# A change to a kernel

A Trainium2 kernel in Tile. Each change is traced through the code before it is run; then its result is given, and at the end why.

## The inputs

The reference program's inputs, by name, type and shape:

~~~text
x: float32 [8, 256, 512]
ctx_2048: float32 [8, 256, 512]
mask_1x1xSxS2_fc1: float32 [1, 1, 256, 256]
mask_Bx1xSxS2_ff1: float32 [8, 1, 256, 256]
L0_xattn_w_q: float32 [512, 512]
L0_xattn_w_k: float32 [512, 512]
L0_xattn_w_v: float32 [512, 512]
L0_xattn_w_o: float32 [512, 512]
L0_xattn_alpha: float32 []
L1_xattn_Wqkv0: float32 [3072, 256]
L1_xattn_Wqkv1: float32 [3072, 256]
L1_xattn_Winj0: float32 [3072, 256]
L1_xattn_Winj1: float32 [3072, 256]
L1_xattn_Wo: float32 [256, 1024]
L1_xattn_bo: float32 [256]
L1_xattn_r_w_bias: float32 [16, 64]
L2_xattn_ln1_s: float32 [512]
L2_xattn_ln1_b: float32 [512]
L2_xattn_w_qkv: float32 [512, 1536]
L2_xattn_b_qkv: float32 [1536]
L2_xattn_w_ao: float32 [512, 512]
L2_xattn_b_ao: float32 [512]
L2_xattn_ln2_s: float32 [512]
L2_xattn_ln2_b: float32 [512]
L2_xattn_w_q: float32 [512, 512]
L2_xattn_b_q: float32 [512]
L2_xattn_w_kv: float32 [512, 1024]
L2_xattn_b_kv: float32 [1024]
L2_xattn_w_co: float32 [512, 512]
L2_xattn_b_co: float32 [512]
L2_xattn_ln3_s: float32 [512]
L2_xattn_ln3_b: float32 [512]
L2_xattn_w1: float32 [512, 2048]
L2_xattn_b1: float32 [2048]
L2_xattn_w2: float32 [2048, 512]
L2_xattn_b2: float32 [512]
L3_xattn_ln1_w: float32 [512]
L3_xattn_ln1_b: float32 [512]
L3_xattn_ln2_w: float32 [512]
L3_xattn_ln2_b: float32 [512]
L3_xattn_maa_x: float32 [512]
L3_xattn_maa_w1: float32 [512, 160]
L3_xattn_maa_w2: float32 [5, 32, 512]
L3_xattn_maa_stack: float32 [1, 5, 512]
L3_xattn_time_decay: float32 [512]
L3_xattn_td_w1: float32 [512, 64]
L3_xattn_td_w2: float32 [64, 512]
L3_xattn_u: float32 [32, 16, 1]
L3_xattn_Wr: float32 [512, 512]
L3_xattn_Wk: float32 [512, 512]
L3_xattn_Wv: float32 [512, 512]
L3_xattn_Wg: float32 [512, 512]
L3_xattn_Wo: float32 [512, 512]
L3_xattn_gn_w: float32 [512]
L3_xattn_gn_b: float32 [512]
L3_xattn_ffn_maa_k: float32 [512]
L3_xattn_ffn_maa_r: float32 [512]
L3_xattn_Wfk: float32 [512, 512]
L3_xattn_Wfr: float32 [512, 512]
L3_xattn_Wfv: float32 [512, 512]
~~~

## The kernel

This version passes the check below. Parts that the changes do not touch are left out, as marked.

~~~python
import math
from contextlib import ExitStack
from itertools import chain
import numpy as _np
import concourse.bass as bass
import concourse.tile as tile
from concourse import mybir
from concourse._compat import with_exitstack
from concourse.masks import make_identity
F32 = mybir.dt.float32
F32R = mybir.dt.float32r
AF = mybir.ActivationFunctionType
# ... lines 13 to 16 left out
P = 128
SH = 256
H = 512
# ... lines 20 to 45 left out
def layer0(k, B, ident, xn, xT, cT, wq, wk, wv, woT, alpha, zout):
    tc, nc = k.tc, k.nc
    scale = 1.0 / math.sqrt(H)
    with ExitStack() as ctx:
# ... lines 50 to 55 left out
        with tc.tile_pool(name="l0s", bufs=2, reuse_waits="tile") as sp:
            for (a, b, dh, dl) in ((wk, wq, MTh, MTl), (wv, woT, WVh, WVl)):
                hl = []
                for nm, src in (("a", a), ("b", b)):
# ... lines 60 to 65 left out
                    hl.append((h_, l_))
# ... lines 67 to 75 left out
        for bp in range(B // 2):
# ... lines 77 to 124 left out
                xr = s2.tile([P, 2, H], F32, name="xr")
# ... lines 126 to 133 left out
def layer1(k, B, ident, z, u, w, woT, bo, rwb, zout):
    tc, nc = k.tc, k.nc
    NP = 8
    NU = (B // 2) * NP
    ET = mybir.EngineType
    with ExitStack() as ctx:
        E = ctx.enter_context
# ... lines 141 to 146 left out
        with tc.tile_pool(name="l1zz", bufs=1, reuse_waits="tile") as zzp:
# ... lines 148 to 155 left out
        xp = pool(name="l1x", bufs=2)
# ... lines 157 to 199 left out
        def gemm(un, t, i, part):
# ... lines 201 to 214 left out
            if i == 0:
                if t == 0:
                    d["X1"], d["X2"] = xp.tile([P, 2, 2, 512], F32R, tag="X1", name="X1"), X2s[un % 2]
                elif t == 1:
                    d["K1"], d["K2"] = xp.tile([P, 2, 2, 512], F32R, tag="K1", name="K1"), K2s[un % 2]
# ... lines 220 to 242 left out
            posts.append((act, rest if t < 2 else None))
        def turn_v(un, bb):
# ... lines 245 to 248 left out
            v = d["V", bb] = vp.tile([P, 4, P], F32, tag="V", name="V")
            posts.append((lambda: nc.scalar.copy(v, ps), None))
# ... lines 251 to 271 left out
                d["P", s // 2] = ppl.tile([P, 2, 512], F32, tag="P", name="Pt")
# ... lines 273 to 278 left out
        def pv(un, g):
# ... lines 280 to 284 left out
            for h in range(2):
                nc.tensor.matmul(pav[h * 64:h * 64 + 64], d["V", bb][:, j, h * 64:h * 64 + 64], Pt[:, h], start=(j == 0), stop=(j == 3))
# ... lines 287 to 293 left out
            if j == 3:
                av = d["av", bb] = ap_.tile([P, 512], F32, tag="av", name="av", bufs=3)
                posts.append((lambda: nc.scalar.copy(av, pav), None))
# ... lines 297 to 302 left out
        def sums(un):
# ... lines 304 to 316 left out
            posts.append((spread, None))
# ... lines 318 to 335 left out
            D = ppl.tile([P, 2, 512], F32, tag="P", name="D")
# ... lines 337 to 352 left out
        def outproj(un, bb, ot):
# ... lines 354 to 358 left out
            posts.append((lambda: nc.vector.tensor_tensor(acc[:, ot, bb], acc[:, ot, bb], po, ALU.add), None))
        def centre(bp, bb):
# ... lines 361 to 373 left out
            posts.append((None, post))
        def variance(bp, bb):
# ... lines 376 to 382 left out
            posts.append((None, lambda: nc.vector.tensor_copy(d["va"][:, 4 * bb:4 * bb + 4], ps)))
# ... lines 384 to 392 left out
        def normed(bp, bb):
# ... lines 394 to 401 left out
            posts.append((None, post))
# ... lines 403 to 416 left out
        for un in range(-1, NU + 1):
            cur, nxt, prv = 0 <= un < NU, un + 1 < NU, un >= 1
            end, last = un == NU, un == NU - 1
            bp = (un - 2) // NP
            done = un >= 2 and (un - 2) % NP == NP - 1 and not end
            for s in range(16):
                todo, posts = posts, []
                for f, _ in todo:
                    if f:
                        f()
                if s < 7:
                    for _, f in todo:
# ... lines 429 to 454 left out
                if s >= 7:
                    for _, f in todo:
                        if f:
                            f()
                if prv and not end:
# ... lines 460 to 464 left out
                    if s in (9, 12):
                        heads(un - 1, s // 12, "av" if last else "ap")
# ... lines 467 to 498 left out
                if last:
# ... lines 500 to 541 left out
def attention(k, B, ident, xin, xout, wq, wk, wv, wo, bq, bk, bv, bo, lns, lnb, mask, kvT):
# ... lines 543 to 547 left out
    with ExitStack() as ctx:
        E = ctx.enter_context
        sp = E(tc.tile_pool(name="atp", bufs=4, reuse_waits="tile"))
        ip = E(tc.tile_pool(name="ati", bufs=1, reuse_waits="tile"))
        sm = E(tc.tile_pool(name="atm", bufs=4, reuse_waits="tile"))
        cp = E(tc.tile_pool(name="atc", bufs=1, reuse_waits="tile"))
        hl = E(tc.tile_pool(name="ath", bufs=1, reuse_waits="tile"))
        cp2 = E(tc.tile_pool(name="atd", bufs=1, reuse_waits="tile"))
        qp = E(tc.tile_pool(name="atq", bufs=2, reuse_waits="tile"))
        xp = E(tc.tile_pool(name="atx", bufs=2, reuse_waits="tile"))
        pg = E(tc.tile_pool(name="atg", bufs=2, space=PSUM, reuse_waits="tile"))
# ... lines 559 to 563 left out
            xi = d["xi"] = ip.tile([P, 4, H], F32, tag="xi", name="xi")
            for bb in range(2):
                nc.sync.dma_start(xi[:, 2 * bb:2 * bb + 2], xin[2 * bp + bb].rearrange("(t p) e -> p t e", p=P))
        def get_mask(b):
            key = b if mask.shape[0] > 1 else 0
            if key not in masks:
                n = 2 if mask.shape[0] > 1 else 1
                m = xp.tile([P, 2, SH], F32, tag="mk", name="mk", bufs=n)
                nc.sync.dma_start(m, mask[key].rearrange("(t p) j -> p t j", p=P))
                c = xp.tile([P, 2, SH], F32, tag="mc", name="mc", bufs=n)
# ... lines 574 to 588 left out
                tc.add_manual_dep(k.mark[eng], getattr(ins, "ins", ins).name, mybir.DependencyInfo(mybir.DependencyClass.NoSync, mybir.DependencyReason.DATA))
        def weight(name, src):
            h_, l_ = [(cp2 if name == "wv" else cp).tile([P, 4, H], F32R, name=name + e) for e in "hl"]
            s3 = src.rearrange("(c p) n -> p c n", p=P)
            for c0 in (0, 2):
                f = sp.tile([P, 2, H], F32, tag="T", name="wst")
                nc.sync.dma_start(f, s3[:, c0:c0 + 2])
                for c in (c0, c0 + 1):
                    ins = nc.scalar.copy(h_[:, c], f[:, c - c0])
                    if name != "wv":
                        pre("a", ins)
                    k.lo("v" if name == "wv" else "p", l_[:, c], f[:, c - c0], h_[:, c])
            return h_, l_
        W = {}
        def stats(bp, tks):
            d = S[bp]
            if "mv" not in d:
                d["mv"] = sm.tile([P, 4, 2], F32, tag="mv", name="mv", bufs=2)
            for tk in tks:
                st = sm.tile([P, 6], F32, tag="st", name="st")
                for ins in (nc.vector.bn_stats(st, d["xi"][:, tk]), nc.vector.bn_aggr(d["mv"][:, tk], st)):
                    if bp == 0:
                        pre("v", ins)
            if 3 in tks:
                d["sd"] = sm.tile([P, 4], F32, tag="sd", name="sd", bufs=2)
                ins = nc.scalar.activation(d["sd"], d["mv"][:, :, 1], AF.Sqrt, bias=k.eps)
                if bp == 0:
                    pre("a2", ins)
        def norm(bp):
            d = S[bp]
            rd = sm.tile([P, 4], F32, tag="rd", name="rd", bufs=2)
            nc.vector.reciprocal(rd, d["sd"])
            for tk in range(4):
                x = d["xi"][:, tk]
                ins = nc.vector.tensor_scalar(x, x, d["mv"][:, tk, 0:1], rd[:, tk:tk + 1], ALU.subtract, ALU.mult)
                if bp == 0:
                    pre("v2", ins)
                nc.gpsimd.tensor_tensor(x, x, s_, ALU.mult)
                nc.gpsimd.tensor_tensor(x, x, b_, ALU.add)
        def turn(bp, tk):
            d = S[bp]
            if tk == 0:
                d["x"] = [hl.tile([P, 4, 512], F32R, tag=n, name=n) for n in ("xh", "xl")]
                if self_kv:
                    d["kv"] = d["x"]
            ps = pg.tile([P, 4, P], F32, tag="g", name="g")
            for c in range(4):
                nc.tensor.transpose(ps[:, c], d["xi"][:, tk, c * P:c * P + P], ident)
            sl = slice(tk * P, tk * P + P)
            h_, l_ = d["x"][0][:, :, sl], d["x"][1][:, :, sl]
            return lambda: k.hi("a", h_, ps), lambda: k.lo("v", l_, ps, h_)
        def load_kv(bp, c):
            d = S[bp]
            if c == 0:
                d["kv"] = [xp.tile([P, 4, 2, SH], F32R, tag=n, name=n, bufs=1).rearrange("p c b s -> p c (b s)") for n in ("kh", "kl")]
            f = xp.tile([P, 2, SH], F32, tag="kf", name="kf")
            nc.sync.dma_start(f, kvT[2 * bp:2 * bp + 2, c * P:c * P + P].rearrange("b p s -> p b s"))
            return None, lambda: k.split(d["kv"][0][:, c], d["kv"][1][:, c], f.rearrange("p b s -> p (b s)"), "p", "p")
        def qk(bp, t, nm):
            d = S[bp]
            xh, xl = d["x"] if nm == "q" else d["kv"]
            os_ = slice(t * P, t * P + P)
            ps = pg.tile([P, 2, SH], F32, tag="g", name="g")
            k.mm3(ps, [(W[nm][0][:, c, os_], W[nm][1][:, c, os_], xh[:, c], xl[:, c]) for c in range(4)])
            T = d[nm, t] = qp.tile([96, 2, 4, SH], F32R, tag=nm, name=nm)
            bias = q_ if nm == "q" else k_
            r0 = 64 if nm == "q" else 32
            def act():
                for h in range(4):
                    hs = slice(32 * h, 32 * h + 32)
                    nc.scalar.activation(T[0:32, :, h], ps[hs], AF.Identity, bias=bias[hs, t:t + 1])
            def rest():
                for h in range(4):
                    hs = slice(32 * h, 32 * h + 32)
                    nc.vector.scalar_tensor_tensor(T[r0:r0 + 32, :, h], ps[hs], bias[hs, t:t + 1], T[0:32, :, h].bitcast(F32), ALU.add, ALU.subtract)
                for bb in range(2):
                    k.hi("p", T[96 - r0:128 - r0, bb], T[0:32, bb].bitcast(F32))
            return act, rest
        def value(bp, tk):
            d = S[bp]
# ... lines 669 to 675 stand in the diff
            b, r0 = 2 * bp + tk // 2, tk % 2 * P
            sl = slice(tk * P, tk * P + P)
            ps = pg.tile([P, H], F32, tag="g", name="g")
            for c in range(4):
                nc.tensor.matmul(ps, d["av", c][:, sl], W["o"][:, c], start=(c == 0), stop=(c == 3))
            xr = d["xr", tk]
            def post():
                nc.vector.tensor_tensor(xr, xr, ps, ALU.add)
                nc.scalar.dma_start(xout[b, r0:r0 + P], xr)
            return None, post
        def load_xr(bp, tk):
            b, r0 = 2 * bp + tk // 2, tk % 2 * P
            xr = S[bp]["xr", tk] = xp.tile([P, H], F32, tag="xr", name="xr")
            nc.sync.dma_start(xr, xin[b, r0:r0 + P])
            return None, lambda: nc.gpsimd.tensor_tensor(xr, xr, bot, ALU.add)
        def scores(u):
            bp, t, bb, hp = u
            d = S[bp]
            ps = d["S", u] = p_s.tile([P, 2, 2, SH], F32, tag="S", name="S")
            for h2 in range(2):
                for it in range(2):
                    h = 2 * hp + h2
                    nc.tensor.matmul(ps[:, h2, it], d["q", t][:, bb, h, it * P:it * P + P], d["k", t][:, bb, h], start=True, stop=True)
        def soft(u):
            bp, t, bb, hp = u
            d = S[bp]
            m, c = get_mask(2 * bp + bb)
            T = d["T", u] = sp.tile([P, 2, 2, SH], F32, tag="T", name="T")
            nc.vector.tensor_tensor(T, d["S", u], m.unsqueeze(1).broadcast_to((P, 2, 2, SH)), ALU.mult)
            mx = sm.tile([P, 4], F32, tag="mx", name="mx")
            for i in range(4):
                sl = T[:, i // 2, i % 2]
                nc.vector.tensor_tensor_reduce(sl, sl, c[:, i % 2], 1.0, -3.0e38, ALU.add, ALU.max, mx[:, i:i + 1])
            nb = sm.tile([P, 4], F32, tag="nb", name="nb")
            nc.vector.tensor_scalar(nb, mx, -scale, None, ALU.mult)
            sums = d["sums", u] = sm.tile([P, 4], F32, tag="sums", name="sums")
            for i in range(4):
                sl = T[:, i // 2, i % 2]
                nc.scalar.activation(sl, sl, AF.Exp, bias=nb[:, i:i + 1], scale=scale, accum_out=sums[:, i:i + 1])
        def scale_p(u):
            d = S[u[0]]
            r = sm.tile([P, 4], F32, tag="r", name="r")
            nc.vector.reciprocal(r, d["sums", u])
            for i in range(4):
                sl = d["T", u][:, i // 2, i % 2]
                nc.gpsimd.tensor_scalar(sl, sl, r[:, i:i + 1], 1.0, ALU.mult, ALU.mult)
        def flip(u, h2):
            d = S[u[0]]
            Tp = p_a.tile([P, 2, SH], F32, tag="T", name="Tp")
            for jt in range(2):
                for it in range(2):
                    nc.tensor.transpose(Tp[:, jt, it * P:it * P + P], d["T", u][:, h2, it, jt * P:jt * P + P], ident)
            PT = d["PT", u, h2] = xp.tile([P, 2, SH], F32, tag="PT", name="PT", bufs=6)
            nc.scalar.copy(PT, Tp)
        def pv(u):
            bp, t, bb, hp = u
            if hp == 0:
                return
            d = S[bp]
            if bb == 0:
                d["av", t] = xp.tile([P, 512], F32, tag="av", name="av", bufs=6)
            pa = p_a.tile([P, SH], F32, tag="av", name="pa")
            for jt in range(2):
                for h in range(4):
                    o = t * P + 32 * h
                    nc.tensor.matmul(pa[32 * h:32 * h + 32], d["v", 2 * bb + jt][:, o:o + 32], d["PT", (bp, t, bb, h // 2), h % 2][:, jt],
                                     start=(jt == 0), stop=(jt == 1), tile_position=(0, 32 * h))
            nc.scalar.activation(d["av", t][:, bb * SH:bb * SH + SH], pa, AF.Identity, bias=v_[:, t:t + 1])
# ... lines 744 to 750 stand in the diff
                    f()
            if 0 <= n < NS:
                scores(unit(n))
            if 2 < n <= NS + 2:
                flip(unit(n - 3), 0)
            if 0 < n <= NS:
                soft(unit(n - 1))
            if 1 < n <= NS + 1:
                scale_p(unit(n - 2))
            for _, f in posts:
                if f:
                    f()
# ... lines 763 to 779 stand in the diff
                    bot = cp2.tile([P, H], F32, name="bot")
# ... lines 781 to 793 stand in the diff
                    todo.append(outproj(bp, o.index(r)))
            if 2 < n <= NS + 2:
                flip(unit(n - 3), 1)
            if 3 < n <= NS + 3:
                pv(unit(n - 4))
            posts = todo
        for _, f in posts:
            f()
def mlp(k, B, ident, xin, xout, w1, b1, w2, b2, lns, lnb):
    tc, nc = k.tc, k.nc
    NB = B // 2
    with ExitStack() as ctx:
        E = ctx.enter_context
        cp = E(tc.tile_pool(name="mlc", bufs=1, reuse_waits="tile"))
        st = E(tc.tile_pool(name="mlst", bufs=3, reuse_waits="tile"))
        xp = E(tc.tile_pool(name="mlx", bufs=1, reuse_waits="tile"))
        sm = E(tc.tile_pool(name="mlm", bufs=4, reuse_waits="tile"))
        hp = E(tc.tile_pool(name="mlh", bufs=3, reuse_waits="tile"))
        pg = E(tc.tile_pool(name="mlg", bufs=4, space=PSUM, reuse_waits="tile"))
        p_o = E(tc.tile_pool(name="mlo", bufs=1, space=PSUM, reuse_waits="tile"))
        rows = lambda x, bp: x[2 * bp:2 * bp + 2].rearrange("b (t p) e -> p (b t) e", p=P)
        X, W1, W2, q_ = {}, {}, {}, []
        def load(dst, src):
            if q_:
                with tc.issue_after(q_[-1]):
                    ins = nc.sync.dma_start(dst, src)
            else:
                ins = nc.sync.dma_start(dst, src)
            q_.append(getattr(ins, "ins", ins))
        def load_in(bp):
            X["xi"] = xp.tile([P, 4, H], F32, tag="xi", name="xi")
            load(X["xi"], rows(xin, bp))
        def normed(bp):
            ln_rows(k, sm, [X["xi"][:, tk] for tk in range(4)], [X["xi"][:, tk] for tk in range(4)], 4)
        def turn(bp, tk):
            if tk == 0:
                X[bp] = [xp.tile([P, 4, 512], F32R, tag=n, name=n, bufs=2) for n in ("xh", "xl")]
            ps = pg.tile([P, 4, P], F32, tag="g", name="g")
            for c in range(4):
                nc.tensor.transpose(ps[:, c], X["xi"][:, tk, c * P:c * P + P], ident)
            xa = hp.tile([P, 4, P], F32, tag="gl", name="xa", bufs=2)
            for c in range(4):
                nc.scalar.activation(xa[:, c], ps[:, c], AF.Identity, bias=b_[:, c:c + 1], scale=s_[:, c:c + 1])
            k.split(X[bp][0][:, :, tk * P:tk * P + P], X[bp][1][:, :, tk * P:tk * P + P], xa, "p", "v")
        load_in(0)
        s_ = cp.tile([P, 4], F32, name="s_")
        load(s_, lns)
        b_ = cp.tile([P, 4], F32, name="b_")
        load(b_, lnb)
        b1t = cp.tile([P, 16], F32, name="b1t")
        load(b1t, b1)
        def weight1(q):
            W1[q] = [cp.tile([P, 4, 512], F32R, name=f"w1{e}{q}") for e in "hl"]
            for c0 in (0, 2):
                f = st.tile([P, 2, 512], F32, tag="w", name="wst")
                load(f, w1.rearrange("(c p) n -> p c n", p=P)[:, c0:c0 + 2, q * 512:q * 512 + 512])
                for c in (c0, c0 + 1):
                    k.split(W1[q][0][:, c], W1[q][1][:, c], f[:, c - c0], "a", "v")
        def weight2(f0):
            W2[f0] = [cp.tile([P, 2, H], F32R, name=f"w2{e}{f0}") for e in "hl"]
            f = st.tile([P, 2, 512], F32, tag="w", name="wst")
            load(f, w2.rearrange("(c p) n -> p c n", p=P)[:, 2 * f0:2 * f0 + 2])
            for c in range(2):
                k.split(W2[f0][0][:, c], W2[f0][1][:, c], f[:, c], "a", "p")
        weight1(0)
        normed(0)
        for tk in range(4):
            turn(0, tk)
        b2t = cp.tile([P, H], F32, name="b2t")
        load(b2t, b2.broadcast_to((P, H)))
        for bp in range(NB):
            xh, xl = X[bp]
            po = [p_o.tile([P, H], F32, tag=f"o{tk}", name="po") for tk in range(4)]
            def second(f, hh, hl):
                wh, wl = (w[:, f % 2] for w in W2[f // 2])
                for tk in range(4):
                    sl = slice(tk * P, tk * P + P)
                    for q, (a, b) in enumerate(((hh, wh), (hh, wl), (hl, wh))):
                        nc.tensor.matmul(po[tk], a[:, sl], b, start=(f == 0 and q == 0), stop=(f == 15 and q == 2))
            prev = []
            for f in range(16):
# ... lines 875 to 883 left out
                prev.append((f, hh, hl))
# ... lines 885 to 890 left out
                if bp + 1 < NB:
# ... lines 892 to 895 left out
                    elif f in (9, 10, 11, 12):
                        turn(bp + 1, f - 9)
                if f == 6:
                    xr = xp.tile([P, 4, H], F32, tag="xr", name="xr")
# ... lines 900 to 913 left out
def layer3a(k, B, ident, xin, gout, oout, st0, s0, w):
    tc, nc = k.tc, k.nc
    with ExitStack() as ctx:
        E = ctx.enter_context
# ... lines 918 to 923 left out
        xp = E(tc.tile_pool(name="tmx", bufs=2, reuse_waits="tile"))
# ... lines 925 to 930 left out
        def load_x(b):
            xi = xp.tile([P, 2, H], F32, tag="xi", name="xi")
# ... lines 933 to 940 left out
        f = xp.tile([P, 2, H], F32, tag="xi", name="f3")
# ... lines 942 to 954 left out
        def mix(b, j):
# ... lines 956 to 958 left out
            for c2 in range(2):
# ... lines 960 to 964 left out
                out.append(ps)
# ... lines 966 to 986 left out
        def proj(b, r):
# ... lines 988 to 996 left out
                xi, xa = d["xi"], ap_.tile([P, 4, SH], F32, name="xa")
# ... lines 998 to 1004 left out
            elif r == -3:
# ... lines 1006 to 1013 left out
                for q, (o0, n) in enumerate(((0, 128), (128, 32))):
# ... lines 1015 to 1017 left out
                    t = xp.tile([P, SH], F32, tag="t", name="t")
                    nc.scalar.activation(t[:n], ps[:n], AF.Tanh)
                    d["xt"].append(t)
# ... lines 1021 to 1032 left out
            elif r == 1:
# ... lines 1034 to 1036 left out
                later.append((d["vv"].rearrange("(c p) t -> p c t", p=P), d["v"]))
# ... lines 1038 to 1048 left out
            elif r == 5:
# ... lines 1050 to 1053 left out
                d["xw"] = xp.tile([P, SH], F32, tag="t", name="t")
# ... lines 1055 to 1067 left out
            if r in (6, 7):
                if r == 6:
                    d["g"] = xp.tile([P, 4, SH], F32, tag="g", name="g", bufs=1)
                nc.scalar.activation(d["g"][:, 2 * (r - 6):2 * (r - 6) + 2], project(b, "Wg", 4, r - 6), AF.Silu)
                if r == 7:
                    later.append((gout[b].rearrange("(c p) t -> p c t", p=P), d["g"]))
# ... lines 1074 to 1081 left out
        def bonus(b, c):
# ... lines 1083 to 1086 left out
            ruk = xp.tile([P, SH], F32, tag="ruk", name="ruk")
# ... lines 1088 to 1101 left out
        def reduce(b, c, q):
            d = S[b]
            if q == 0:
                d["po", c] = p_o.tile([P, SH], F32, tag="o", name="po")
                cv = d["cv", c] = xp.tile([P, SH], F32, tag="cv", name="cv")
# ... lines 1107 to 1111 left out
            if q == 1:
                for g in range(4):
                    nc.tensor.matmul(po[32 * g:32 * g + 32], pm[:, g], cv, start=False, stop=True, tile_position=(0, 32 * g))
                oT = d["oT", c] = xp.tile([P, SH], F32, tag="oT", name="oT")
                nc.scalar.copy(oT, po)
        def store(b, c):
# ... lines 1118 to 1120 left out
            if c == 0:
                S[b]["on"] = xp.tile([P, 2, H], F32, tag="xi", name="on")
# ... lines 1123 to 1125 left out
            if c == 3:
                later.append((oout[b].rearrange("(t p) e -> p t e", p=P), on))
        unit = lambda n: (n // 8, n % 8 // 2, n % 2)
        E(tc.manual_schedule(engines={mybir.EngineType.Pool, mybir.EngineType.DVE, mybir.EngineType.PE}))
        NS = 8 * B
        for n in range(-14, NS + 3):
            if -4 <= n < NS - 4 and n % 2 == 0:
                load_A(*unit(n + 4)[:2])
            if -2 <= n < NS - 2:
# ... lines 1135 to 1137 left out
            if 0 < n <= NS:
                reduce(*unit(n - 1))
            if 1 < n <= NS + 1 and n % 2 == 1:
                store(*unit(n - 2)[:2])
            if -1 <= n < NS - 1 and n % 2 == 1:
# ... lines 1143 to 1147 left out
            if 0 <= n < NS:
                scan(*unit(n))
def layer3b(k, B, ident, xin, gin, oin, xout, st0, w):
    tc, nc = k.tc, k.nc
    NB = B // 2
    with ExitStack() as ctx:
        E = ctx.enter_context
        pool = lambda **a: E(tc.tile_pool(reuse_waits="tile", **a))
        cp = pool(name="cmc", bufs=1)
        xp = pool(name="cmx", bufs=2)
# ... lines 1158 to 1163 left out
        def load(bp, tk):
            d = S.setdefault(bp, {})
            b, ts_ = 2 * bp + tk // 2, slice(tk % 2 * P, tk % 2 * P + P)
            o = d["o", tk] = xp.tile([P, 32, 16], F32, tag="og", name="og", bufs=3)
            nc.sync.dma_start(o.rearrange("p h j -> p (h j)"), oin[b, ts_])
            gT = d["g", tk] = xp.tile([P, 4, P], F32, tag="gT", name="gT", bufs=3)
            nc.sync.dma_start(gT, gin[b].rearrange("(c p) t -> p c t", p=P)[:, :, ts_])
            if tk == 0:
                d["x1"] = xp.tile([P, 4, H], F32, tag="x1", name="x1")
            nc.sync.dma_start(d["x1"][:, tk], xin[b, ts_])
        for tk in range(2):
# ... lines 1175 to 1184 left out
        def weight(n):
            h_ = wp.tile([P, 4, H], F32R, name=n + "h")
            l_ = wp.tile([P, 4, H], F32R, name=n + "l")
            for c0 in (0, 2):
                f = xp.tile([P, 2, H], F32, tag="wst", name="wst")
# ... lines 1190 to 1195 left out
        def norm(bp, tk):
# ... lines 1197 to 1203 left out
            sq = xp.tile([P, 32, 16], F32, tag="sq", name="sq")
# ... lines 1205 to 1215 left out
            y = d["y", tk] = xp.tile([P, 4, P], F32, tag="y", name="y")
# ... lines 1217 to 1219 left out
        def outp(bp, tk):
# ... lines 1221 to 1223 left out
            if tk == 0:
                d["xa"] = xp.tile([P, 4, 2, SH], F32, tag="xa", name="xa")
# ... lines 1226 to 1229 left out
            xn = xp.tile([P, H], F32, tag="xn", name="xn")
# ... lines 1231 to 1293 left out
        for bp in range(NB):
# ... lines 1295 to 1299 left out
def tile_kernel(ctx, tc, *aps):
    a = dict(zip(_ORDER, aps))
    B = 8
# ... lines 1303 to 1325 left out
def _layouts(i):
# ... lines 1327 to 1334 left out
    B = x.shape[0]
# ... lines 1336 to 1367 left out
def kernel(**inputs):
# ... lines 1369 to 1375 left out
    for name, v in _layouts(inputs).items():
        v = _np.ascontiguousarray(v)
        arrays[f"in_{name}_dram"] = v
        _ORDER.append(name)
        args.append(nc.dram_tensor(f"in_{name}_dram", v.shape, _mybir.dt.from_np(v.dtype), kind="ExternalInput").ap())
    _ORDER.append("out")
    args.append(nc.dram_tensor("out_0_dram", (8, SH, H), F32, kind="ExternalOutput").ap())
# ... lines 1383 to 1386 left out
~~~

## The check

Each version is built for the chip and then run in the instruction-level simulator with its race detector on. The run must end, and the outputs must be finite and agree with the reference within bounds. A version can fail by a data race, a semaphore race, a deadlock, NaN or inf, wrong values, a read of memory that it has not written, or a refusal by the build. The simulator fills memory that was never written with NaN and refuses most reads of bytes that still belong to an earlier tile. Tile gives a tile its slot at its first write; tiles of one tag take their slots in the order in which the code first writes them, while other ready work may be reordered; a deadlock over slots is found when the kernel is built.

## Change 1, to the kernel above

~~~diff
--- before.py
+++ after.py
@@ -669,7 +669,7 @@
             sl = slice(tk * P, tk * P + P)
             ps = pg.tile([P, H], F32, tag="g", name="g")
             k.mm3(ps, [(d["kv"][0][:, c, sl], d["kv"][1][:, c, sl], W["v"][0][:, c], W["v"][1][:, c]) for c in range(4)])
-            V = d["v", tk] = xp.tile([P, H], F32, tag="V", name="V", bufs=6)
+            V = d["v", tk] = xp.tile([P, H], F32, tag="V", name="V", bufs=8)
             return lambda: nc.scalar.copy(V, ps), None
         def outproj(bp, tk):
             d = S[bp]
@@ -744,7 +744,7 @@
         unit = lambda n: (n // 16, n % 16 // 4, n % 4 // 2, n % 2)
         NS = 16 * NB
         posts = []
-        for n in range(-10, NS + 13):
+        for n in range(-12, NS + 13):
             todo = []
             for f, _ in posts:
                 if f:
@@ -763,17 +763,17 @@
             for bp in range(NB):
                 r = n - 16 * bp
                 last = bp == NB - 1
-                if r == -10 and bp > 0:
+                if r == -12 and bp > 0:
                     load_in(bp)
-                if r == -10 and bp == 0:
+                if r == -12 and bp == 0:
                     W["q"] = weight("wq", wq)
                     W["k"] = weight("wk", wk)
                     q_, k_, v_ = col("bq", bq), col("bk", bk), col("bv", bv)
-                if r in (-9, -8):
-                    stats(bp, (0, 1) if r == -9 else (2, 3))
-                if r == -7:
+                if r in (-11, -10):
+                    stats(bp, (0, 1) if r == -11 else (2, 3))
+                if r == -9:
                     norm(bp)
-                if r == -5 and bp == 0:
+                if r == -6 and bp == 0:
                     W["v"] = weight("wv", wv)
                     W["o"] = cp2.tile([P, 4, H], F32, name="wot")
                     nc.sync.dma_start(W["o"], wo.rearrange("(c p) n -> p c n", p=P))
@@ -781,13 +781,13 @@
                     nc.sync.dma_start(bot, bo.broadcast_to((P, H)))
                 if not self_kv and -8 <= r < -4:
                     todo.append(load_kv(bp, r + 8))
-                if r in (-6, -5):
-                    todo += [turn(bp, 2 * (r + 6)), turn(bp, 2 * (r + 6) + 1)]
-                if -4 <= r < 12 and r % 4 < 2:
-                    todo.append(qk(bp, r // 4 + 1, "qk"[r % 4]))
-                if r in (-2, -1, 2, 3):
-                    todo.append(value(bp, {-2: 0, -1: 1, 2: 2, 3: 3}[r]))
-                o = (20, 21, 22, 23) if last else (22, 23, 26, 27)
+                if r in (-8, -6):
+                    todo += [turn(bp, r + 8), turn(bp, r + 9)]
+                if -6 < r < 10 and r % 2:
+                    todo.append(qk(bp, (r + 5) // 4, "kq"[r % 4 // 2]))
+                if r in (-2, 0, 2, 4):
+                    todo.append(value(bp, r // 2 + 1))
+                o = (20, 21, 22, 23) if last else (22, 24, 26, 28)
                 if r + 2 in o:
                     todo.append(load_xr(bp, o.index(r + 2)))
                 if r in o:
~~~

### Trace

1. The diff by hunk.
   - Tag `V` in `xp` (SBUF) goes from `bufs=6` to `bufs=8`.
   - The loop starts at `n = -12` instead of -10.
   - `load_in` and the q/k weights move from r = -10 to -12. `stats` moves to (-11, -10) and `norm` to -9. The `wv`, `wot` and `bot` load moves from -5 to -6.
   - `turn` moves from r = -6, -5 to r = -8, -6, still two per step (tag `g` in PSUM, tags `xh`/`xl` in `hl`).
   - `qk` moves from r%4 in (0, 1) to odd r in -5..9 (tag `g`, tags `q`/`k` in `qp`).
   - `value` moves from -2, -1, 2, 3 to -2, 0, 2, 4.
   - `outproj` for a bp that is not the last moves from 22, 23, 26, 27 to 22, 24, 26, 28, and `load_xr` runs two steps before each.

2. `qk` indices. `(r + 5) // 4` and `"kq"[r % 4 // 2]` give these pairs:
   - r=-5: t0 q (-5%4=3, 3//2=1). r=-3: t0 k.
   - r=-1: t1 q. r=1: t1 k.
   - r=3: t2 q. r=5: t2 k.
   - r=7: t3 q. r=9: t3 k.

   All eight pairs occur once. `scores` uses t at r = 4t..4t+3, and a post runs one step after its `qk`. The tightest is t3 k, with post at r=10 and first use at r=12. Closed.

3. `qp` has `bufs=2`. Does q t2 overwrite q t0 too early? `act` for q t2 runs at the start of r=4, and the last `scores` on t0 was at r=3. q t3 writes at r=8, after t1's last read at 7. The next bp's q t0 is at r'=-5, which is r=11; it writes at r=12, after t2's reads at 8..11. The k tiles come two steps later still. Closed.

4. `V`. `r // 2 + 1` gives tk 0, 1, 2, 3 at r=-2, 0, 2, 4, with copies at -1, 1, 3, 5. `pv(unit(n - 4))` for bb=0, hp=1 first runs at r=5 and needs tk 0, 1. For bb=1 it first runs at r=7 and needs tk 2, 3. The previous bp's V is read until r=19, which is r'=3; eight slots hold both sets. Growth is 2 × 2048 = 4096 bytes per partition; the pool total cannot be formed from the printed lines.

5. Start of the pipeline. Weights at -12, stats at -11/-10, norm at -9, turns at -8 and -6 with writes at -7 and -5. `qk` at r=-5 is issued after the posts of that step, so all four column blocks of `xh`/`xl` are written first. `W["v"]` at -6 precedes `value` at -2. `load_kv` runs at -8..-5 with posts until -4, before the first k at -3. The new `xi` at r'=-12 (r=4) follows the last `turn` of the old one at r=-6. Closed.

6. `outproj`. `av` has 6 slots. The old four are written by r=19; the next bp's t0 arrives at r=21, t1 at 25, t2 at 29. The last `outproj` reads at 28, so t2 finds a released slot. `xr` with two slots is loaded at 20, 22, 24, 26 and used in posts at 23, 25, 27, 29; the load at 24 follows the post at 23. Closed.

7. Does `g` (2 slots) survive `outproj` plus two turns in one step? At r=24 of bp the turns of bp+2 run (r''=-8). The third tile waits for `outproj`'s add on VectorE, in the next step after `soft` and `scale_p`. `soft` reads scores already issued on TensorE before those turns, and `scale_p` reads sums from earlier ScalarE work. Nothing the add needs lies behind the blocked transposes, so this combination by itself has no cycle.

8. `xh`/`xl` come from `hl = E(tc.tile_pool(name="ath", bufs=1, ...))` with no `bufs` override, so bp+1's tiles need bp's released. `turn` of bp+1 is at r'=-8, which is r=8 of bp. Is bp's `xh` finished by then? For q yes (r=7). But `if self_kv: d["kv"] = d["x"]`, and by step 2 the t3 `k` runs at r=9. It reads `xh[:, c], xl[:, c]` from the old tiles. Before the change the turns were at r=10 and the last `qk` at r=9, so the read came first.

9. Trips with bp=0, self-attention.
   - n=7: `qk(0, 3, "q")` takes a `g` slot; its posts at n=8 release it.
   - n=8: `turn(1, 0)` and `turn(1, 1)` take both `g` slots, A and B. They read `xi`, so they can run.
   - n=9, start: `k.hi("a", h_, ps)` for A is the first write of the new `xh`, and it needs the old `xh` released. That waits for every reader, including `qk(0, 3, "k")`.
   - n=9, the bp loop: `qk(0, 3, "k")` asks for `ps = pg.tile([P, 2, SH], F32, tag="g", ...)`. Both slots are A and B. They are freed only after `k.hi` and `k.lo` have read them.

   So `k.hi` on A waits for the old `xh`, whose last reader is `qk`. `qk` waits for a `g` slot, whose release waits for `k.hi` and `k.lo`.

10. Can reordering break the cycle? First writes in a tag keep code order, so `qk`'s `g` tile comes after A and B. The new `xh` comes after the old one in its single slot. B cannot free early either: its `k.hi` and `k.lo` write the same new tiles. No engine order enters the argument, so the cycle holds on every schedule.

11. Does cross-attention share it? There `x` is last read at r=7, so A and B drain. The `kh`/`kl` tiles (`bufs=1`) are first written by GpSimd at r=9, after waiting for the t3 k `qk`; that `qk` needs only A or B drained by ScalarE and VectorE. No cycle there. The lines that set `self_kv` and call `attention` are left out; the `self_kv` branches point to a self-attention call. `B = 8` gives four bp, so bp=1 exists.

12. Weighing. Indices, V, q/k, `av` and `xr` close. The one fault is the early `turn` at r'=-8 against the last k projection at r=9: with one `xh` slot and two `g` slots it forms a closed wait in self-attention, on any schedule. The forecast is a deadlock over slots, found at the build.

Verdict before the run: it deadlocks (chance of passing: 5 in 100).

### Result

The version deadlocked.

~~~text
DeadlockException: Deadlock detected!
Tile xi_14916 (needed by I-14917, InstDMACopy from kernel.py::566) is waiting for a slot of tag 'xi' (without tag= or offset=, a tile's tag is its name) of pool 'ati' (bufs=1); all of that tag's slots are held by xi_13892.
Tile xr_15185 (needed by I-15186, InstDMACopy from kernel.py::689) is waiting for a slot of tag 'xr' (without tag= or offset=, a tile's tag is its name) of pool 'atx' (bufs=2); all of that tag's slots are held by xr_14900, xr_15041.
Tile xh_14150 (needed by I-14169, InstTensorCopy from kernel.py::28) is waiting for a slot of tag 'xh' (without tag= or offset=, a tile's tag is its name) of pool 'ath' (bufs=1); all of that tag's slots are held by xh_13541.
Tile g_14205 (needed by I-14206, InstMatmult from kernel.py::43) is waiting for a slot of tag 'g' (without tag= or offset=, a tile's tag is its name) of pool 'atg' (bufs=2); all of that tag's slots are held by g_14152, g_14157.
If the tiles on a line above must be live at the same time, raise bufs= for their tag or give some of them another tag.
  line 1383, in kernel: with _tile.TileContext(nc) as tc:
~~~

## Trying a fix

Step 9 of the trace found this cycle. `xh_14150`, first written by I-14169, waits for `xh_13541`; `g_14205`, needed by I-14206, waits for `g_14152` and `g_14157`, the two early `turn` tiles. The `xi_14916` and `xr_15185` lines are likely consequences of it.

~~~diff
--- before.py
+++ after.py
@@ -782,8 +782,8 @@
                 if not self_kv and -8 <= r < -4:
                     todo.append(load_kv(bp, r + 8))
-                if r in (-8, -6):
-                    todo += [turn(bp, r + 8), turn(bp, r + 9)]
-                if -6 < r < 10 and r % 2:
-                    todo.append(qk(bp, (r + 5) // 4, "kq"[r % 4 // 2]))
+                if -8 < r < -4:
+                    todo += [turn(bp, tk) for tk in {-7: (0,), -6: (1,), -5: (2, 3)}[r]]
+                if r == -4 or (-4 < r < 10 and r % 2):
+                    todo.append(qk(bp, (r + 5) // 4, "q" if r == -4 else "kq"[r % 4 // 2]))
                 if r in (-2, 0, 2, 4):
                     todo.append(value(bp, r // 2 + 1))
~~~

The first `turn` now falls at r=9 of the previous bp, behind its last k `qk`, so the old `xh` drains first. Turns take 1, 1 and 2 `g` tiles; with `qk` or `outproj` beside them no step takes more than two. q t0 moves to -4, after all four turns' posts, and its `qp` slot is free by then. No space is added. The two extra `V` tiles, whose pool total is not printed, and the left-out lines remain the risk. Chance of passing: 86 in 100.

The patched version passed the check.

The run confirms that the slot deadlock is gone; the patched version was not run on a chip. The patch cures the fault: the first `turn` now asks for its tiles after the last k `qk`. It gives up the turns on every other step and puts q t0 one step later, at r=-4. The move of q t0 was not tested alone. The left-out lines named as a risk stopped nothing here.

## Why change 1 failed

The rule comes from the check's text: tiles of one tag are first written in code order. So a `g` tile asked for after the two turn tiles cannot pass them, and the new `xh` cannot pass the old one in its single slot. In the kernel before the change, `if r in (-6, -5)` put the turns at r = 10 and 11, after the last `qk` at r = 9.

On a chip. The build stops while the instructions are being ordered, so no program exists and nothing reaches a chip.

The trace in hindsight. The forecast was right, and steps 8 and 9 decided it. One false word: step 2's "The tightest is t3 k". Recounted, every t has the same margin: the k posts run at r = -2, 2, 6, 10 and the first `scores` at 0, 4, 8, 12. The verdict does not rest on it.

The result bears out step 9, and with it the self-attention call that step 11 could only infer. It does not test step 7's combination at r = 24, which the patched version no longer contains, nor by itself what step 11 says of cross-attention. Steps 9 and 11 rest partly on left-out lines: where `self_kv` is set, and the bodies of `k.hi` and `k.lo`. The trace named no second fault, and the patched version showed none.

To carry over. When a software pipeline stage is moved earlier, find the last reader of each old tile whose slot its new tiles must take. If the code puts that reader after the moved stage, check that the reader needs no slot whose release itself waits for those new tiles to be written.
